# Rescheduling of the two router fronts: own PSUM bank for the router transposes, routing issued earlier before FFN 1, and normalised-row buffers borrowed from the pair buffer in FFN 2

A Trainium2 kernel in raw Bass, reviewed for correctness before it was run.

## The reference

~~~python
import numpy as np
import jax
import jax.numpy as jnp
def _softmax(x, axis=-1):
    return jax.nn.softmax(x, axis=axis)
def _gelu(x):
    return jax.nn.gelu(x, approximate=True)
def _silu(x):
    return jax.nn.silu(x)
def _sigmoid(x):
    return jax.nn.sigmoid(x)
def _layernorm(x, axis=-1, eps=1e-05):
    m = jnp.mean(x, axis=axis, keepdims=True)
    v = jnp.var(x, axis=axis, keepdims=True)
    return (x - m) / jnp.sqrt(v + eps)
def _scatter_add(tgt, idx, src, axis=0):
    return tgt.at[idx].add(src)
def _segment_sum(src, seg, n):
    return jax.ops.segment_sum(src, seg, n)
kernel_name = 'mk_macaron_d1_jaxref_r8_a52be8'
def setup_inputs(seed: int=0):
    np.random.seed(seed)
    _w = jnp.asarray
    def _L0_attn_setup():
        import jax, jax.numpy as jnp
        import numpy as np
        E = 256
        H = 3
        key = jax.random.key(seed)
        ks = jax.random.split(key, 6)
        B, N = (4, 256)
        x = jax.random.normal(ks[0], (B, N, E), dtype=jnp.float32)
        Wq = jax.random.normal(ks[1], (H, E, E), dtype=jnp.float32) * 0.02
        Wk = jax.random.normal(ks[2], (H, E, E), dtype=jnp.float32) * 0.02
        Wv = jax.random.normal(ks[3], (H, E, E), dtype=jnp.float32) * 0.02
        fc_w = jax.random.normal(ks[4], (E, E), dtype=jnp.float32) * 0.02
        fc_b = jax.random.normal(ks[5], (E,), dtype=jnp.float32) * 0.02
        return {'x': x, 'Wq': Wq, 'Wk': Wk, 'Wv': Wv, 'fc_w': fc_w, 'fc_b': fc_b}
    _L0_attn_in = _L0_attn_setup()
    def _L0_ffn_setup():
        import jax, jax.numpy as jnp
        import numpy as np
        B, S, H = (1, 128, 256)
        F = 128
        E = 16
        K = 2
        NS = 1
        ROUTE_SCALE = 1.0
        key = jax.random.key(seed)
        ks = jax.random.split(key, 8)
        def w(k, shape, fan_in):
            return jax.random.normal(k, shape, jnp.float32) * fan_in ** (-0.5)
        return {'hidden_states': jax.random.normal(ks[0], (B, S, H), jnp.float32), 'gate_w': w(ks[1], (H, E), H), 'expert_bias': jnp.zeros((E,), jnp.float32), 'shared_gate_w': w(ks[2], (H, F * NS), H), 'shared_up_w': w(ks[3], (H, F * NS), H), 'shared_down_w': w(ks[4], (F * NS, H), F * NS), 'experts_gate_up': w(ks[5], (E, H, 2 * F), H), 'experts_down': w(ks[6], (E, F, H), F)}
    _L0_ffn_in = _L0_ffn_setup()
    _d = {'L0_attn_x': _L0_attn_in['x'], 'L0_attn_Wq': _L0_attn_in['Wq'], 'L0_attn_Wk': _L0_attn_in['Wk'], 'L0_attn_Wv': _L0_attn_in['Wv'], 'L0_attn_fc_w': _L0_attn_in['fc_w'], 'L0_attn_fc_b': _L0_attn_in['fc_b'], 'L0_ffn_gate_w': _L0_ffn_in['gate_w'], 'L0_ffn_expert_bias': _L0_ffn_in['expert_bias'], 'L0_ffn_shared_gate_w': _L0_ffn_in['shared_gate_w'], 'L0_ffn_shared_up_w': _L0_ffn_in['shared_up_w'], 'L0_ffn_shared_down_w': _L0_ffn_in['shared_down_w'], 'L0_ffn_experts_gate_up': _L0_ffn_in['experts_gate_up'], 'L0_ffn_experts_down': _L0_ffn_in['experts_down']}
    _x0 = _d['L0_attn_x']
    _d['L0_attn_x'] = jax.random.normal(jax.random.fold_in(jax.random.key(seed), 1), (4, 512, 256), dtype=_x0.dtype)
    del _x0
    return _d
def reference(L0_attn_x, L0_attn_Wq, L0_attn_Wk, L0_attn_Wv, L0_attn_fc_w, L0_attn_fc_b, L0_ffn_gate_w, L0_ffn_expert_bias, L0_ffn_shared_gate_w, L0_ffn_shared_up_w, L0_ffn_shared_down_w, L0_ffn_experts_gate_up, L0_ffn_experts_down):
    def _L0_attn_ref(x, Wq, Wk, Wv, fc_w, fc_b):
        import jax, jax.numpy as jnp
        import numpy as np
        E = 256
        H = 3
        Q = jnp.einsum('bne,hde->hbnd', x, Wq)
        K = jnp.einsum('bne,hde->hbnd', x, Wk)
        V = jnp.einsum('bne,hde->hbnd', x, Wv)
        scale = 1.0 / jnp.sqrt(jnp.float32(E))
        scores = jnp.einsum('hbnd,hbmd->hbnm', Q, K) * scale
        w = jax.nn.softmax(scores, axis=2)
        attn = jnp.einsum('hbnm,hbmd->hbnd', w, V)
        mean = jnp.mean(attn, axis=0)
        return mean @ fc_w.T + fc_b
    def _L0_ffn_ref(hidden_states, gate_w, expert_bias, shared_gate_w, shared_up_w, shared_down_w, experts_gate_up, experts_down):
        import jax, jax.numpy as jnp
        import numpy as np
        B, S, H = (1, 128, 256)
        F = 128
        E = 16
        K = 2
        NS = 1
        ROUTE_SCALE = 1.0
        b, s, h = hidden_states.shape
        x = hidden_states.reshape(-1, h)
        T = x.shape[0]
        router_logits = (x @ gate_w).astype(jnp.float32)
        scores = jax.nn.sigmoid(router_logits)
        _, selected = jax.lax.top_k(scores + expert_bias[None, :], K)
        top_scores = jnp.take_along_axis(scores, selected, axis=1)
        top_scores = top_scores / (top_scores.sum(-1, keepdims=True) + 1e-20)
        top_scores = top_scores * ROUTE_SCALE
        shared = jax.nn.silu(x @ shared_gate_w) * (x @ shared_up_w) @ shared_down_w
        comb = jnp.zeros((T, E), jnp.float32).at[jnp.arange(T)[:, None], selected].add(top_scores)
        routed = jnp.zeros_like(x)
        for e in range(E):
            gu = x @ experts_gate_up[e]
            g, u = jnp.split(gu, 2, axis=-1)
            routed = routed + comb[:, e:e + 1] * (jax.nn.silu(g) * u @ experts_down[e])
        return (shared + routed).reshape(b, s, h)
    x = L0_attn_x
    x = x + 0.5 * _L0_ffn_ref(_layernorm(x, axis=-1), L0_ffn_gate_w, L0_ffn_expert_bias, L0_ffn_shared_gate_w, L0_ffn_shared_up_w, L0_ffn_shared_down_w, L0_ffn_experts_gate_up, L0_ffn_experts_down)
    x = x + _L0_attn_ref(_layernorm(x, axis=-1), L0_attn_Wq, L0_attn_Wk, L0_attn_Wv, L0_attn_fc_w, L0_attn_fc_b)
    x = x + 0.5 * _L0_ffn_ref(_layernorm(x, axis=-1), L0_ffn_gate_w, L0_ffn_expert_bias, L0_ffn_shared_gate_w, L0_ffn_shared_up_w, L0_ffn_shared_down_w, L0_ffn_experts_gate_up, L0_ffn_experts_down)
    return x
_drawn_inputs = setup_inputs
def setup_inputs(seed=0):
    import zlib
    import numpy as np
    out = dict(_drawn_inputs(seed))
    spreads = {'L0_ffn_expert_bias': (0.0, 0.1)}
    factors = {'L0_attn_Wq': 8.0,
     'L0_attn_Wk': 8.0,
     'L0_attn_Wv': 6.719,
     'L0_attn_fc_w': 7.094,
     'L0_attn_fc_b': 4.942}
    for name, (base, spread) in spreads.items():
        noise = np.random.default_rng([zlib.crc32(name.encode()), seed]).standard_normal(out[name].shape)
        drawn = base * np.exp(spread * noise) if base else spread * noise
        out[name] = jnp.asarray(drawn.astype(out[name].dtype))
    for name, factor in factors.items():
        out[name] = (out[name] * factor).astype(out[name].dtype)
    return out
~~~

## The kernel before

This version passed the check below.

Parts that the change does not touch are left out, as marked.

~~~python
from contextlib import ExitStack
import numpy as np
import concourse.bass as bass
from concourse import mybir
F32 = mybir.dt.float32
F32R = mybir.dt.float32r
F16 = mybir.dt.float16
I32 = mybir.dt.int32
U32 = mybir.dt.uint32
ALU = mybir.AluOpType
ACT = mybir.ActivationFunctionType
AX = mybir.AxisListType.X
P = 128
BANK = 512
class Counter:
    def __init__(self, ctx, nc, name):
        self.handle = ctx.enter_context(nc.semaphore(name))
        self.value = 0
    def mark(self, instruction, by=1):
        instruction.then_inc(self.handle, by)
        self.value += by
        return (self, self.value)
def tiles_per_word(experts):
    return 24 // (experts.bit_length() - 1)
def macaron(nc, x_in, w_pack, wq, wk, wv, fc_t, fc_b, gate, bias, pack, out):
    B, N, H = x_in.shape
    T = B * N
    NT = T // P
    TB = N // P
    KH = H // P
    NW = w_pack.shape[0]
    E = NW - 1
    F = P
    HEADS = wq.shape[0]
    TOPK = 2
    PAIRS = 6
    PICKS = 4
    SLOT_TILES = T * TOPK // P + E - 1
    EPS = 1e-5
    WCOLS = KH * 2 * F + H
    GU = 2 * F
    XN_BUFS = 4
    E_BITS = E.bit_length() - 1
    WORDS = pack.shape[1]
    PER_LOAD = tiles_per_word(E)
    Q_SCALE = 1.0 / float(np.sqrt(H))
    x_rows = x_in.rearrange("b (t p) h -> (b t) p h", p=P)
    out_rows = out.rearrange("b (t p) h -> (b t) p h", p=P)
    xn_dram = nc.dram_tensor("xn_dram", (T, H), F32, kind="Internal").ap()
    y_dram = nc.dram_tensor("y_dram", (SLOT_TILES * P, H), F32, kind="Internal").ap()
    pe, act, dve, pool, sp = nc.tensor, nc.scalar, nc.vector, nc.gpsimd, nc.sync
    with ExitStack() as ctx:
        def sbuf(name, shape, dt):
            return ctx.enter_context(nc.sbuf_tensor(name, shape, dt))
# ... lines 55 to 57 left out
        def wait(engine, *tokens):
            for token in tokens:
                if token is None:
                    continue
                sem, value = token
# ... lines 63 to 66 left out
        x_sb = sbuf("x_sb", [P, NT, H], F32)
        w_hi = sbuf("w_hi", [P, NW * WCOLS], F32R)
        w_lo = sbuf("w_lo", [P, NW * WCOLS], F32R)
        a_sp = sbuf("a_sp", [P, 2, HEADS, KH, H], F32R)
        b_sp = sbuf("b_sp", [P, 2, HEADS, KH, H], F32R)
# ... lines 72 to 80 left out
        ident = sbuf("ident", [P, P], F32)
        before = sbuf("before", [P, P], F16)
        ones = sbuf("ones", [P, P], F16)
        fcb_sb = route[:, 6, 0:H]
# ... lines 85 to 91 left out
        pick_tile = sbuf("pick_tile", [P, PICKS, SLOT_TILES + 1], F16)
        stats = sbuf("stats", [P, 3, TB, 6], F32)
        moments = sbuf("moments", [P, NT, 2], F32)
        variance = sbuf("variance", [P, NT], F32)
        rstd = sbuf("rstd", [P, NT], F32)
        columns = sbuf("columns", [P, TB + 2], F32)
        minus_half, tile_start, tile_expert = columns[:, 0:TB], columns[:, TB:TB + 1], columns[:, TB + 1:TB + 2]
        top8 = sbuf("top8", [P, NT, 8], F32)
        top8_at = sbuf("top8_at", [P, NT, 8], U32)
        top_at = sbuf("top_at", [P, TOPK, NT], F32)
        weight = sbuf("weight", [P, TOPK, NT], F32)
        total_w = sbuf("total_w", [P, NT], F32)
        slot = sbuf("slot", [P, TOPK, NT], F32)
        slot_i = sbuf("slot_i", [P, TOPK, NT], I32)
        lane_i = sbuf("lane_i", [P, TOPK, NT], I32)
        tile_i = sbuf("tile_i", [P, TOPK, NT], I32)
        tile_f = sbuf("tile_f", [P, TOPK, NT], F32)
        count_i = sbuf("count_i", [P, 2, E], I32)
        ends = sbuf("ends", [P, 2, 2 * E], F32)
        by_expert = sbuf("by_expert", [P, 2, E], F32)
        starts, tile_le = by_expert[:, 0], by_expert[:, 1]
        pack_sb = sbuf("pack_sb", [P, WORDS], F32)
        expert_words = sbuf("expert_words", [1, WORDS], I32)
        gather_at = sbuf("gather_at", [P, SLOT_TILES + 1], U32)
        softmax_row = sbuf("softmax_row", [P, 3, 2, 1], F32)
        row_max, row_sum, row_inv = (softmax_row[:, i] for i in range(3))
        bank = [ctx.enter_context(nc.psum_tensor(f"bank{i}", [P, BANK], F32)) for i in range(8)]
        s_const = counter("s_const")
        s_small = counter("s_small")
        s_fcb = counter("s_fcb")
        s_x = [counter(f"s_x{b}") for b in range(B)]
        s_stage = [counter(f"s_stage{i}") for i in range(4)]
        s_wsplit_hi = counter("s_wsplit_hi")
        s_wsplit_lo = counter("s_wsplit_lo")
        s_wsplit_lo_dve = counter("s_wsplit_lo_dve")
        s_raw = counter("s_raw")
        s_fold = counter("s_fold")
        s_fold_hi = counter("s_fold_hi")
        s_fold_lo = counter("s_fold_lo")
        s_ln = counter("s_ln")
        s_rstd = counter("s_rstd")
        s_xn_out = [counter(f"s_xn_out{i}") for i in range(XN_BUFS)]
        s_t = counter("s_t")
        s_t_hi = counter("s_t_hi")
        s_t_lo = counter("s_t_lo")
        s_router = counter("s_router")
        s_score = counter("s_score")
        s_route = counter("s_route")
        s_rank = counter("s_rank")
        s_pick = counter("s_pick")
        s_pick_pool = counter("s_pick_pool")
        s_inv = counter("s_inv")
        s_row = [counter(f"s_row{i}") for i in range(4)]
        s_xrow = [counter(f"s_xrow{i}") for i in range(4)]
        s_gu = counter("s_gu")
        s_silu = counter("s_silu")
        s_act = counter("s_act")
        s_hT = counter("s_hT")
        s_hT_hi = counter("s_hT_hi")
        s_hT_lo = counter("s_hT_lo")
        s_y = counter("s_y")
        s_y_act = counter("s_y_act")
        s_y_out = [counter(f"s_y_out{i}") for i in range(3)]
        s_pair = [counter(f"s_pair{i}") for i in range(PAIRS)]
        s_res = counter("s_res")
        s_g = counter("s_g")
        s_g_hi = counter("s_g_hi")
        s_g_lo = counter("s_g_lo")
        s_s = counter("s_s")
        s_max = counter("s_max")
        s_exp = counter("s_exp")
        s_e_hi = counter("s_e_hi")
        s_e_lo = counter("s_e_lo")
        s_v = counter("s_v")
        s_inv_sum = counter("s_inv_sum")
        s_v_hi = counter("s_v_hi")
        s_v_lo = counter("s_v_lo")
        s_o = counter("s_o")
        s_out = counter("s_out")
        def three_pass(dst, lhs, rhs, first=True, last=True):
            n = len(lhs)
            for k in range(n):
                for i, (l, r) in enumerate(((0, 0), (0, 1), (1, 0))):
                    m = pe.matmul(dst, lhs[k][l], rhs[k][r], start=(first and k == 0 and i == 0),
                                  stop=(last and k == n - 1 and i == 2), skip_group_check=True)
            return m
        pool.memset(ident[:], 0.0)
        pool.memset(before[:], 1.0)
        pool.memset(minus_half, -0.5)
        pool.iota(expert_no[:], [[1, E]], base=0, channel_multiplier=0, allow_small_or_imprecise_dtypes=True)
# ... lines 182 to 189 left out
        pool.affine_select(out=ident[:], in_=ident[:], compare_op=ALU.not_equal, fill=1.0, base=0,
                           pattern=[[-1, P]], channel_multiplier=1)
        constants = s_const.mark(pool.affine_select(out=before[:], in_=before[:], compare_op=ALU.is_gt, fill=0.0,
                                                    base=0, pattern=[[1, P]], channel_multiplier=-1))
        x_loaded = []
# ... lines 195 to 202 left out
        small_loaded = (s_small, s_small.value)
        weight_ready = [None] * NW
        stages = [buf[:, i * WCOLS:(i + 1) * WCOLS] for buf in (stage, raw) for i in range(2)]
        split_done = [[] for _ in stages]
        def split_weight(n, w):
            i = n % len(stages)
            loaded = weight_loaded[n]
            cols = slice(w * WCOLS, (w + 1) * WCOLS)
# ... lines 211 to 216 left out
            weight_ready[w] = [lo]
            if n + len(stages) < NW:
                load_weight(n + len(stages))
        order = [E] + list(range(E))
        weight_loaded = {}
        def load_weight(n):
            i = n % len(stages)
            wait(sp, *split_done[i])
            weight_loaded[n] = s_stage[i].mark(sp.dma_start(stages[i], w_pack[order[n]]), 16)
        for n in range(len(stages)):
            load_weight(n)
        fold_in_free = []
# ... lines 229 to 231 left out
        def load_fold():
            is_v, head = folds[len(fold_loaded)]
            left, right = (wv[head], fc_t) if is_v else (wq[head], wk[head])
            wait(sp, *fold_in_free)
# ... lines 236 to 238 left out
        def fold():
            if len(folded) == len(folds):
                return
            is_v, head = folds[len(folded)]
            dst, scale = (b_sp, 1.0 / HEADS) if is_v else (a_sp, Q_SCALE)
            wait(pe, fold_loaded[-1], *fold_bank_free)
            for e in range(KH):
                for k in range(KH):
# ... lines 247 to 254 left out
            lo = s_fold_lo.mark(dve.scalar_tensor_tensor(out=dst[:, 1, head], in0=src, scalar=scale,
                                                         in1=dst[:, 0, head].bitcast(F32),
                                                         op0=ALU.mult, op1=ALU.subtract))
            fold_bank_free[:] = [lo]
            folded[(is_v, head)] = [lo]
            if len(fold_loaded) < len(folds):
                load_fold()
        fold_bank_free = []
        folded = {}
        def norm_stats(t, ready):
            wait(dve, ready)
            return s_ln.mark(dve.bn_stats(stats[:, t // TB % 3, t % TB, :], x_sb[:, t, :]))
        def norm_scale(b, measured):
# ... lines 268 to 274 left out
            return s_rstd.mark(pool.tensor_tensor(rstd[:, cols], variance[:, cols], minus_half, ALU.pow))
        xn_bufs = [xn[:, i] for i in range(2)] + [raw[:, at:at + H] for at in (2 * WCOLS, 2 * WCOLS + H)]
        xn_ring = {"at": 0, "size": XN_BUFS}
        xn_free = [[] for _ in xn_bufs]
        def norm_rows(t, scaled):
            i = xn_ring["at"] % xn_ring["size"]
            xn_ring["at"] += 1
            wait(dve, scaled, *xn_free[i])
            xn_free[i] = []
            return i, s_ln.mark(dve.tensor_scalar(xn_bufs[i], x_sb[:, t, :], moments[:, t, 0:1], rstd[:, t:t + 1],
                                                  ALU.subtract, ALU.mult))
        gathers_done = []
        def store_rows(t, i, ready):
            wait(sp, ready, *gathers_done)
            stored = s_xn_out[i].mark(sp.dma_start(xn_dram[t * P:(t + 1) * P, :], xn_bufs[i]), 16)
            xn_free[i].append(stored)
            return stored
        class Ring:
            def __init__(self, places, free):
                self.places, self.free, self.at = places, [list(free) for _ in places], 0
            def users(self):
                return [tok for free in self.free for tok in free]
        def turn(src, ready, ring):
            j = ring.at % len(ring.places)
            ring.at += 1
            n, at = ring.places[j]
            ps = bank[n][:, at:at + KH * P].rearrange("p (k n) -> p k n", k=KH)
            wait(pe, constants, ready, *ring.free[j])
            for k in range(KH):
                m = pe.transpose(ps[:, k, :], src[:, k * P:(k + 1) * P], ident[:])
            return j, ps, s_t.mark(m)
        def split_turned(ring, j, ps, turned, hi_dst, lo_dst, dst_free):
            wait(act, turned, *dst_free)
            hi = s_t_hi.mark(act.copy(hi_dst, ps))
            wait(dve, hi, *dst_free)
            lo = s_t_lo.mark(dve.tensor_tensor(lo_dst, ps, hi_dst.bitcast(F32), ALU.subtract))
            ring.free[j] = [lo]
            return [lo]
        logits_all = bank[7][:, BANK - NT * E:]
        xt32 = [route[:, 4 + i, :].rearrange("p (k n) -> p k n", k=KH) for i in range(2)]
        xt32_free, xt32_full = [[], []], [None, None]
        def router_turn(t, ring, src, ready):
            i = t % 2
            j, ps, turned = turn(src, ready, ring)
            wait(act, turned, *xt32_free[i])
            xt32_full[i] = s_t_hi.mark(act.copy(xt32[i], ps))
            ring.free[j] = [xt32_full[i]]
            return turned
        side_ring = Ring(((7, 0),), [])
        def router(t, before):
            i = t % 2
            wait(pe, xt32_full[i], small_loaded, *side_ring.users(), *before)
            for k in range(KH):
                m = pe.matmul(logits_all[:, t * E:(t + 1) * E], xt32[i][:, k, :], gate_raw[:, k, :],
# ... lines 329 to 338 left out
        PICKERS = [(dve, s_pick), (pool, s_pick_pool), (dve, s_pick), (dve, s_pick)]
        PACKED_AT = (NT + 1) * E + SLOT_TILES + 1
        shift = P.bit_length() - 1
        def step(instruction):
            tok = s_route.mark(instruction)
            wait(dve, tok)
            return tok
        def choose(t0, t1, logits_ready, before):
            n = t1 - t0
            logits = logits_all[:, t0 * E:t1 * E].rearrange("p (t e) -> p t e", t=n)
            wait(act, logits_ready, *before)
            scored = s_score.mark(act.activation(score[:, t0:t1], logits, ACT.Sigmoid))
            side_ring.free[0] = side_ring.free[0] + [scored]
            yield
            wait(dve, scored, small_loaded, constants)
# ... lines 354 to 375 left out
        def assign(chosen, before_rank, routed):
            wait(pe, constants, *chosen, *before_rank)
            for t in range(NT):
                pe.matmul(rank[:, t, :], before[:], choice[:, t, :], start=(t == 0), stop=False,
                          skip_group_check=True)
                m = pe.matmul(rank[:, t + 1:NT + 1, :], ones[:],
# ... lines 382 to 416 left out
            GROUP = PICKS // 2
            for n0 in range(0, len(pairs_of) + GROUP, GROUP):
                for n in range(max(n0 - GROUP, 0), n0):
                    i = n % PICKS
                    wait(pe, made[i])
                    used[i] = s_inv.mark(pe.matmul(index, pick_lane[:, i, :], pick_tile[:, i, :],
                                                   start=(n == 0), stop=(n == len(pairs_of) - 1)))
                for n in range(n0, min(n0 + GROUP, len(pairs_of))):
                    (t, k), i = pairs_of[n], n % PICKS
                    engine, sem = PICKERS[i]
# ... lines 427 to 449 left out
        SHARED, SLOT = "shared", "slot"
        H_LAG, LAG = 3, 4
        def ffn(routed, early, xt_half, ring, before, raw_before, between):
            xt_ring = xT[:, xt_half].rearrange("p s k n -> p (s k n)").rearrange("p (i s k n) -> p i s k n", s=2,
                                                                                 k=KH, n=P)
            row_free = [list(raw_before) for _ in range(4)]
            xt_free, xt_ready = [list(before) for _ in range(3)], [None] * 3
            h_free, h_ready, hT_bank_free = [list(raw_before), list(raw_before)], [None, None], list(before)
            ht_free, gu_free, y_free = [list(before), list(before)], [list(before), list(before)], list(before)
            items = ([(SHARED, t) for t in range(early)] + [(SLOT, j) for j in range(SLOT_TILES)]
                     + [(SHARED, t) for t in range(early, NT)])
# ... lines 461 to 474 left out
            def load_ahead(s):
                while len(loads) < min(s + 4, len(items)):
                    kind, j = items[len(loads)]
                    if len(loads) > s and (stored[j] is None if kind == SHARED else "indexed" not in routed):
                        break
                    loads.append(load(len(loads)))
            def pick_weights(n):
                kind, j = items[n]
                if kind == SHARED:
                    return lambda part, at, size: (w_hi, w_lo)[part][:, E * WCOLS + at:E * WCOLS + at + size]
                wait(pe, routed["experts"])
                if j % PER_LOAD == 0:
                    word["value"] = pe.value_load(expert_words[0:1, j // PER_LOAD:j // PER_LOAD + 1], min_val=0,
                                                  max_val=E ** PER_LOAD - 1)
                base = ((word["value"] >> (E_BITS * (j % PER_LOAD))) & (E - 1)) * WCOLS
                return lambda part, at, size: (w_hi, w_lo)[part][:, bass.ds(base + at, size)]
            def sink(n, y, made):
                kind, j = items[n]
# ... lines 493 to 502 left out
                return copied
            for s in range(len(items) + LAG):
                d, g, v = s - LAG, s - 1, s - H_LAG
                load_ahead(s)
                if 0 <= v < len(items):
                    c = v % 2
                    wait(pe, h_ready[c], *hT_bank_free)
# ... lines 510 to 516 left out
                    hT_bank_free = ht_ready[c] = [lo]
                if s < len(items):
                    j, ps, turned = turn(row_buf[:, s % 4, :], loads[s], ring)
                    row_free[s % 4] = [turned]
                    xt_ready[s % 3] = split_turned(ring, j, ps, turned, xt_ring[:, s % 3, 0], xt_ring[:, s % 3, 1],
                                                   xt_free[s % 3])
                if 0 <= g < len(items):
                    c = g % 2
                    if g == 0:
                        weights[0] = pick_weights(0)
                        wait(pe, *weight_ready[E])
                    if g == early:
                        for w in range(NW):
                            wait(pe, *weight_ready[w])
                    wait(pe, *xt_ready[g % 3], *gu_free[c])
# ... lines 532 to 540 left out
                    gu_free[c] = [h_ready[c]]
                    if g + 1 < len(items):
                        weights[g + 1] = pick_weights(g + 1)
                if d >= 0:
# ... lines 545 to 552 left out
                between(s, s >= early + SLOT_TILES - 1 + LAG)
            gathers_done[:] = list(last_row.values())
            return [*y_free, *hT_bank_free, *gu_free[0], *gu_free[1], *ht_free[0], *ht_free[1], *ring.users(),
                    *xt_free[0], *xt_free[1], *xt_free[2], *h_free[0], *h_free[1], *row_free[0], *row_free[1],
                    *row_free[2], *row_free[3]]
        y_stores = [[], [], []]
        pairs_read = []
        pair_buf = stage[:].rearrange("p (i h) -> p i h", i=PAIRS)
        pair_free = [[] for _ in range(PAIRS)]
        def gather_pair(t, routed):
            toks = []
            for k in range(TOPK):
                i = (t * TOPK + k) % PAIRS
                wait(pool, routed["slots"], *[s for ss in y_stores for s in ss], *pair_free[i],
                     *[tok for done in split_done for tok in done])
                toks.append(s_pair[i].mark(pool.indirect_dma_start(
                    pair_buf[:, i, :], None, y_dram,
                    bass.IndirectOffsetOnAxis(ap=slot_i[:, k, t:t + 1].bitcast(U32), axis=0)), 16))
            pairs_read.extend(toks)
            del pairs_read[:-PAIRS]
            return toks
        def combine(t, toks, routed, ready):
            for k in range(TOPK):
                i = (t * TOPK + k) % PAIRS
                wait(dve, toks[k], ready, routed["weights"])
                ready = s_res.mark(dve.scalar_tensor_tensor(
                    out=x_sb[:, t, :], in0=pair_buf[:, i, :], scalar=weight[:, k, t:t + 1], in1=x_sb[:, t, :],
                    op0=ALU.mult, op1=ALU.add))
                pair_free[i] = [ready]
            return ready
        def run(generator):
            for _ in generator:
                pass
        residual = [x_loaded[t // TB] for t in range(NT)]
        stored, logit = [None] * NT, [None] * NT
        measured, scaled = [None] * NT, [None] * B
        splits = iter(enumerate(order))
        def next_split():
            for n, w in splits:
                split_weight(n, w)
                break
        def measure(b):
            for t in range(b * TB, (b + 1) * TB):
                measured[t] = norm_stats(t, residual[t])
            scaled[b] = norm_scale(b, measured)
        def ffn_front(b, ring, before):
            rows = {}
            for q in range(TB + 2):
                if q >= 2:
                    router(b * TB + q - 2, before)
                if 1 <= q <= TB:
                    i, done = rows.pop(q - 1)
                    xn_free[i].append(router_turn(b * TB + q - 1, ring, xn_bufs[i], done))
                if q < TB:
                    rows[q] = norm_rows(b * TB + q, scaled[b])
                    stored[b * TB + q] = store_rows(b * TB + q, *rows[q])
                yield
        def routing(routed, picked, before_rank):
            yield from assign(picked, before_rank, routed)
            yield from gate_weights(routed)
        def choose_into(picked, b0, b1, before):
            for got in choose(b0 * TB, b1 * TB, logit[b1 * TB - 1], before):
                yield
            picked.append(got)
        routed1, picked1, pairs = {}, [], {}
        def front1():
            measure(0)
            yield
            for b in range(B):
                if b + 1 < B:
                    measure(b + 1)
                    yield
                yield from ffn_front(b, side_ring, [])
                if b == B - 2:
                    yield from choose_into(picked1, 0, B - 1, [])
            yield from choose_into(picked1, B - 1, B, [])
            yield from routing(routed1, picked1, fold_bank_free)
        attn_in = [None] * NT
        xt_batch_free = [[], []]
        fcb = {}
        def attn_front(b):
            AHEAD = 2
            for q in range(TB + AHEAD):
                if q >= AHEAD:
                    t = b * TB + q - AHEAD
                    residual[t] = combine(t, pairs[t], routed1, residual[t])
                    measured[t] = norm_stats(t, residual[t])
                if q < TB:
                    pairs[b * TB + q] = gather_pair(b * TB + q, routed1)
                if q == TB + AHEAD - 1:
                    scaled[b] = norm_scale(b, measured)
                yield
            rows = {}
            for q in range(TB + 1):
                t = b * TB + q
                if q > 0:
                    i, done = rows.pop(q - 1)
                    cols = slice((q - 1) * P, q * P)
                    j, ps, turned = turn(xn_bufs[i], done, side_ring)
                    attn_in[t - 1] = split_turned(side_ring, j, ps, turned, xT[:, b % 2, 0, :, cols],
                                                  xT[:, b % 2, 1, :, cols], xt_batch_free[b % 2])
                    xn_free[i].append(turned)
                if q < TB:
                    rows[q] = norm_rows(t, scaled[b])
                    wait(dve, rows[q][1], fcb["loaded"])
                    residual[t] = s_res.mark(dve.tensor_tensor(x_sb[:, t, :], x_sb[:, t, :], fcb_sb, ALU.add))
                yield
        r1, a0 = front1(), attn_front(0)
        EARLY1 = NT // 2
        PER1, FOLD_EVERY = 7, 16
        next(r1)
        next(r1)
        for _ in range(NW):
            next_split()
            next(r1)
        def between1(s, gathering):
            if s < EARLY1:
                for _ in range(PER1):
                    next(r1, None)
                if s == EARLY1 - 1:
                    run(r1)
                    fold_in_free[:] = [routed1["weights"]]
                    load_fold()
                    wait(sp, routed1["slots"])
                    fcb["loaded"] = s_fcb.mark(sp.dma_start(fcb_sb, fc_b), 16)
            elif s % (2 if gathering else FOLD_EVERY) == 1:
                fold()
            if gathering:
                next(a0, None)
        ring = Ring(((0, 0), (1, 0)), [])
        xn_ring["size"] = 2
        raw_users = [tok for toks in split_done[2:] + xn_free[2:] for tok in toks]
        ffn1_users = ffn(routed1, EARLY1, 1, ring, [], raw_users, between1)
        for _ in range(2 * HEADS):
            fold()
        run(a0)
        e32 = raw[:, 0:2 * N].rearrange("p (i n) -> p i n", i=2)
        S_BANKS, G_BANKS, V_BANK, O_BANKS = (0, 1), (2, 6), 3, (4, 5)
        y1_stored = [tok for toks in y_stores for tok in toks]
        g_bank_free, g_free = [list(ffn1_users), list(ffn1_users)], []
        s_free = [list(ffn1_users), list(ffn1_users)]
        v_bank_free, o_free = list(ffn1_users), list(ffn1_users)
        e_free, v_free = [list(ffn1_users), list(ffn1_users)], [[], []]
        e32_free = [ffn1_users + y1_stored, ffn1_users + y1_stored]
        xn_ring["size"] = XN_BUFS
        xn_free[2:] = [ffn1_users + y1_stored, ffn1_users + y1_stored]
        g_made, g_ready = [None, None], [None, None]
        units = [(b, h, m) for b in range(B) for h in range(HEADS) for m in range(TB)]
        scores_done, pv_ready = {}, {}
        def make_g(b, h, f):
            wait(pe, *[tok for t in range(b * TB, (b + 1) * TB) for tok in attn_in[t]], *folded[(False, h)],
                 *g_bank_free[f])
            lhs = [[a_sp[:, part, h, k, f * P:(f + 1) * P] for part in range(2)] for k in range(KH)]
            rhs = [[xT[:, b % 2, part, k, :] for part in range(2)] for k in range(KH)]
            g_made[f] = s_g.mark(three_pass(bank[G_BANKS[f]][:], lhs, rhs))
# ... lines 708 to 727 left out
        def attn_exp(u, mx):
            i = u % 2
            wait(act, mx, *e32_free[i])
            ex = s_exp.mark(act.activation(e32[:, i, :], bank[S_BANKS[i]][:], ACT.Exp, bias=row_max[:, i, :],
                                           accum_out=row_sum[:, i, :]))
            s_free[i] = [ex]
            return ex
        def attn_split(u, ex):
# ... lines 736 to 741 left out
            lo = s_e_lo.mark(pool.tensor_tensor(e_sp[:, i, 1, :], e32[:, i, :], e_sp[:, i, 0, :].bitcast(F32),
                                                ALU.subtract))
            e32_free[i] = [lo]
            return iv, lo
        def attn_values(u, iv, e_lo):
# ... lines 747 to 764 left out
        def mix(u):
            b, h, m = units[u]
            i = u % 2
            first, last = (h == 0 and m == 0), (h == HEADS - 1 and m == TB - 1)
            wait(pe, *pv_ready[u], *(o_free if first else []))
            for q in range(TB):
                dst = bank[O_BANKS[q // 2]][:, (q % 2) * H:(q % 2 + 1) * H]
                lhs = [[e_sp[:, i, part, q * P:(q + 1) * P] for part in range(2)]]
                rhs = [[v_sp[:, i, part, :] for part in range(2)]]
                mm = three_pass(dst, lhs, rhs, first=(first and q % 2 == 0), last=last)
            done = s_o.mark(mm)
            e_free[i], v_free[i] = [done], [done]
# ... lines 777 to 779 left out
        def attn_out(b, done):
# ... lines 781 to 786 left out
            o_free = [residual[t]]
        routed2, picked2 = {}, []
        PER_BATCH = HEADS * TB
        U = len(units)
        def previous_front(b):
            yield
            yield
            measure(b - 1)
            yield
            yield from ffn_front(b - 1, side_ring, [])
            if b == B - 1:
                yield from choose_into(picked2, 0, b, [routed1["weights"]])
        for f in range(KH):
            make_g(0, 0, f)
            split_g_hi(f)
            split_g_lo(f)
        mixed = 0
        sides = []
        for u in range(U):
            if True:
                b, h, m = units[u]
                if h == 0 and m == 0:
                    sides = [attn_front(b + 1)] if b + 1 < B else []
                    if b > 0:
                        sides.append(previous_front(b))
                nxt = units[u + 1] if (m == TB - 1 and u + 1 < U) else None
                if m == 0 and mixed < u - 1:
                    mixed = mix(mixed)
                if nxt:
                    for f in range(KH):
                        make_g(nxt[0], nxt[1], f)
                attn_scores(u)
                if nxt:
                    g_free = [scores_done[u]]
                    split_g_hi(0)
                mx = attn_max(u)
                if nxt:
                    split_g_hi(1)
                    split_g_lo(0)
                    split_g_lo(1)
                ex = attn_exp(u, mx)
                if mixed < u - 1:
                    mixed = mix(mixed)
                iv, e_lo = attn_split(u, ex)
                vmade = attn_values(u, iv, e_lo)
                if u % PER_BATCH == PER_BATCH - 1:
                    xt_batch_free[b % 2] = [vmade, scores_done[u]]
                for side in sides:
                    next(side, None)
                if b == B - 1 and u % PER_BATCH > 7:
                    next(sides[-1], None)
        while mixed < U:
            mixed = mix(mixed)
        for side in sides:
            run(side)
        attention_done = [*o_free, *xt_batch_free[0], *xt_batch_free[1], *s_free[0], *s_free[1], *v_bank_free,
                          *g_bank_free[0], *g_bank_free[1]]
        xn_ring["size"] = 2
        EARLY2, PER2 = 12, 3
        def front2():
            measure(B - 1)
            yield
            yield from ffn_front(B - 1, side_ring, attention_done)
            yield from choose_into(picked2, B - 1, B, [routed1["weights"]])
            yield from routing(routed2, picked2, attention_done)
        tail = {}
        def tail2():
            AHEAD = 2
            for t in range(NT + AHEAD):
                if t < NT:
                    pairs[t] = gather_pair(t, routed2)
                if t >= AHEAD:
                    q = t - AHEAD
                    ready = combine(q, pairs[q], routed2, residual[q])
                    wait(sp, ready)
                    tail["stored"] = s_out.mark(sp.dma_start(out_rows[q], x_sb[:, q, :]), 16)
                yield
        r2, t2 = front2(), tail2()
        for _ in range(4):
            next(r2)
        def between2(s, gathering):
            if s < EARLY2:
                for _ in range(PER2):
                    next(r2, None)
                if s == EARLY2 - 1:
                    run(r2)
            if gathering:
                next(t2, None)
        ring = Ring(((0, 0), (1, 0)), attention_done)
        ffn(routed2, EARLY2, 0, ring, attention_done, [*e32_free[0], *e32_free[1], *xn_free[2], *xn_free[3]], between2)
        run(t2)
        wait(sp, tail["stored"])
def kernel(L0_attn_x, L0_attn_Wq, L0_attn_Wk, L0_attn_Wv, L0_attn_fc_w, L0_attn_fc_b, L0_ffn_gate_w,
           L0_ffn_expert_bias, L0_ffn_shared_gate_w, L0_ffn_shared_up_w, L0_ffn_shared_down_w,
           L0_ffn_experts_gate_up, L0_ffn_experts_down):
    import concourse.bacc as bacc
    from concourse.bass_utils import run_bass_kernel_spmd
    shared_gu = np.concatenate([L0_ffn_shared_gate_w, L0_ffn_shared_up_w], axis=1)[None]
    gate_up = np.concatenate([L0_ffn_experts_gate_up, shared_gu])
    down = np.concatenate([L0_ffn_experts_down, np.asarray(L0_ffn_shared_down_w)[None]])
    nw, hidden, gu = gate_up.shape
    gate_up = gate_up.reshape(nw, hidden // P, P, gu).transpose(0, 2, 1, 3).reshape(nw, P, -1)
    arrays = {
        "x": L0_attn_x,
        "w_pack": np.concatenate([gate_up, down], axis=2),
        "wq": L0_attn_Wq,
        "wk": L0_attn_Wk,
        "wv": L0_attn_Wv,
        "fc_t": np.asarray(L0_attn_fc_w).T,
        "fc_b": np.broadcast_to(np.asarray(L0_attn_fc_b), (P, hidden)),
        "gate": L0_ffn_gate_w,
        "bias": np.broadcast_to(np.asarray(L0_ffn_expert_bias), (P, nw - 1)),
    }
    experts, per = nw - 1, tiles_per_word(nw - 1)
    tile = np.arange(P)[:, None]
    words = np.arange(-(-(L0_attn_x.shape[0] * L0_attn_x.shape[1] * 2 // P + experts - 1) // per))[None]
    arrays["pack"] = np.where(tile // per == words, float(experts) ** (tile % per), 0.0).astype(np.float32)
    arrays = {f"in_{k}": np.ascontiguousarray(v) for k, v in arrays.items()}
    nc = bacc.Bacc("TRN2", target_bir_lowering=False, num_devices=1)
    args = [nc.dram_tensor(k, v.shape, mybir.dt.from_np(v.dtype), kind="ExternalInput").ap() for k, v in arrays.items()]
    out = nc.dram_tensor("out", arrays["in_x"].shape, F32, kind="ExternalOutput").ap()
    macaron(nc, *args, out)
    result = run_bass_kernel_spmd(nc, [arrays], core_ids=[0])
    return result.results[0]["out"]
~~~

## The change

In `front1` and `front2` the router front gets its own transpose slot in PSUM bank 6, so its transposes there no longer take turns with logit matmuls and attention transposes in bank 7. Before FFN 1, the whole front, the expert choice and much of the routing are issued alongside the weight splits, which lets the early shared part shrink from eight tiles to six. Before FFN 2, the last batch's front and the unfinished choice of the first three batches move into the FFN loop. That front keeps four row buffers by borrowing two idle slots of `pair_buf`, each with a fresh DMA semaphore.

~~~diff
--- before.py
+++ after.py
@@ -129,9 +129,9 @@
         s_fold_hi = counter("s_fold_hi")
         s_fold_lo = counter("s_fold_lo")
         s_ln = counter("s_ln")
         s_rstd = counter("s_rstd")
-        s_xn_out = [counter(f"s_xn_out{i}") for i in range(XN_BUFS)]
+        s_xn_out = [counter(f"s_xn_out{i}") for i in range(XN_BUFS + 2)]
         s_t = counter("s_t")
         s_t_hi = counter("s_t_hi")
         s_t_lo = counter("s_t_lo")
         s_router = counter("s_router")
@@ -597,13 +597,15 @@
             scaled[b] = norm_scale(b, measured)
         def ffn_front(b, ring, before):
             rows = {}
             for q in range(TB + 2):
-                if q >= 2:
+                if q >= 2 and ring is side_ring:
                     router(b * TB + q - 2, before)
                 if 1 <= q <= TB:
                     i, done = rows.pop(q - 1)
                     xn_free[i].append(router_turn(b * TB + q - 1, ring, xn_bufs[i], done))
+                if q >= 2 and ring is not side_ring:
+                    router(b * TB + q - 2, before)
                 if q < TB:
                     rows[q] = norm_rows(b * TB + q, scaled[b])
                     stored[b * TB + q] = store_rows(b * TB + q, *rows[q])
                 yield
@@ -614,20 +616,19 @@
             for got in choose(b0 * TB, b1 * TB, logit[b1 * TB - 1], before):
                 yield
             picked.append(got)
         routed1, picked1, pairs = {}, [], {}
+        front_ring = Ring(((6, 0),), [])
         def front1():
             measure(0)
             yield
             for b in range(B):
                 if b + 1 < B:
                     measure(b + 1)
                     yield
-                yield from ffn_front(b, side_ring, [])
-                if b == B - 2:
-                    yield from choose_into(picked1, 0, B - 1, [])
-            yield from choose_into(picked1, B - 1, B, [])
-            yield from routing(routed1, picked1, fold_bank_free)
+                yield from ffn_front(b, front_ring, [])
+            yield from choose_into(picked1, 0, B, [])
+            yield from routing(routed1, picked1, front_ring.users())
         attn_in = [None] * NT
         xt_batch_free = [[], []]
         fcb = {}
         def attn_front(b):
@@ -657,14 +658,15 @@
                     wait(dve, rows[q][1], fcb["loaded"])
                     residual[t] = s_res.mark(dve.tensor_tensor(x_sb[:, t, :], x_sb[:, t, :], fcb_sb, ALU.add))
                 yield
         r1, a0 = front1(), attn_front(0)
-        EARLY1 = NT // 2
-        PER1, FOLD_EVERY = 7, 16
+        EARLY1 = 6
+        PRE1, PER1, FOLD_EVERY = 50, 3, 16
         next(r1)
         next(r1)
-        for _ in range(NW):
-            next_split()
+        for n in range(PRE1):
+            if NW * (n + 1) // PRE1 > NW * n // PRE1:
+                next_split()
             next(r1)
         def between1(s, gathering):
             if s < EARLY1:
                 for _ in range(PER1):
@@ -826,32 +828,38 @@
                     split_g_lo(1)
                 ex = attn_exp(u, mx)
                 if mixed < u - 1:
                     mixed = mix(mixed)
+                next(sides[0], None)
                 iv, e_lo = attn_split(u, ex)
                 vmade = attn_values(u, iv, e_lo)
                 if u % PER_BATCH == PER_BATCH - 1:
                     xt_batch_free[b % 2] = [vmade, scores_done[u]]
-                for side in sides:
-                    next(side, None)
+                if len(sides) > 1:
+                    next(sides[1], None)
                 if b == B - 1 and u % PER_BATCH > 7:
                     next(sides[-1], None)
         while mixed < U:
             mixed = mix(mixed)
-        for side in sides:
-            run(side)
         attention_done = [*o_free, *xt_batch_free[0], *xt_batch_free[1], *s_free[0], *s_free[1], *v_bank_free,
                           *g_bank_free[0], *g_bank_free[1]]
-        xn_ring["size"] = 2
-        EARLY2, PER2 = 12, 3
+        xn_raw_free = xn_free[2] + xn_free[3]
+        xn_bufs[2:] = [pair_buf[:, i, :] for i in range(2)]
+        xn_free[2:] = [list(pair_free[i]) for i in range(2)]
+        s_xn_out[2:] = s_xn_out[4:]
+        EARLY2, PER2 = 12, 4
+        front_ring.free[0] = attention_done
         def front2():
             measure(B - 1)
             yield
-            yield from ffn_front(B - 1, side_ring, attention_done)
+            yield from ffn_front(B - 1, front_ring, attention_done)
+            yield from sides[0]
             yield from choose_into(picked2, B - 1, B, [routed1["weights"]])
-            yield from routing(routed2, picked2, attention_done)
+            yield from routing(routed2, picked2, front_ring.users())
         tail = {}
         def tail2():
+            for i in range(2):
+                pair_free[i] += xn_free[2 + i]
             AHEAD = 2
             for t in range(NT + AHEAD):
                 if t < NT:
                     pairs[t] = gather_pair(t, routed2)
@@ -861,10 +869,8 @@
                     wait(sp, ready)
                     tail["stored"] = s_out.mark(sp.dma_start(out_rows[q], x_sb[:, q, :]), 16)
                 yield
         r2, t2 = front2(), tail2()
-        for _ in range(4):
-            next(r2)
         def between2(s, gathering):
             if s < EARLY2:
                 for _ in range(PER2):
                     next(r2, None)
@@ -872,9 +878,9 @@
                     run(r2)
             if gathering:
                 next(t2, None)
         ring = Ring(((0, 0), (1, 0)), attention_done)
-        ffn(routed2, EARLY2, 0, ring, attention_done, [*e32_free[0], *e32_free[1], *xn_free[2], *xn_free[3]], between2)
+        ffn(routed2, EARLY2, 0, ring, attention_done, [*e32_free[0], *e32_free[1], *xn_raw_free], between2)
         run(t2)
         wait(sp, tail["stored"])
 def kernel(L0_attn_x, L0_attn_Wq, L0_attn_Wk, L0_attn_Wv, L0_attn_fc_w, L0_attn_fc_b, L0_ffn_gate_w,
            L0_ffn_expert_bias, L0_ffn_shared_gate_w, L0_ffn_shared_up_w, L0_ffn_shared_down_w,
~~~

## The check

The check is the build for the chip, then a run in the instruction-level simulator with its race detector on. The run must end, and the outputs must be finite and agree with the reference within bounds. The ways it can end:

A. it passes
B. a data race: two accesses to the same memory (SBUF, PSUM or DRAM) that nothing orders, a PSUM bank conflict among them
C. a semaphore race: a wait that different increments can meet, or an increment or clear that is not ordered with a wait and can change what the wait sees
D. deadlock or hang: instructions wait on each other for ever, whether the build finds the cycle, the simulator stops, or the run times out
E. NaN or inf turns up in an output or on the way
F. wrong values: finite, but they differ from the reference by more than the check allows
G. a read of memory that was never written or still holds another tile's data, or an access out of bounds
H. the build refuses the kernel: no space, an operand or instruction that the hardware rules do not allow, or a check of the builder such as low-precision accumulation
I. the chip stops the program with an error

## The review, before the run

**Bank 6.** `front_ring = Ring(((6, 0),), [])` puts PE transposes in columns 0 to 255, which ACT reads through `act.copy(xt32[i], ps)`.
- Each `turn` waits for `ring.free[j]`, the previous copy.
- Rank matmuls receive `front_ring.users()`, evaluated after the last front, so they wait for copy 15. Their `start=(t == 0)` clears the whole bank's written-bits, so leftover transposes do not matter.
- Folds load behind `routed1["weights"]`, later still.
- Attention uses bank 6 through `G_BANKS`. `front_ring.free[0] = attention_done` contains `g_bank_free[1]`.
- FFN 2's bank numbers are hidden. The transpose ring takes 0 and 1; two gate/up banks, one hT and one y fit 2 to 5. The old `before_rank` arguments agree with rank and fold sharing bank 6.

**Bank 7.** Router matmuls still wait for `side_ring.users()`. At b=3, `previous_front` gets 12+4=16 steps. Nine reach the end of its front, and the tenth issues the sigmoid and adds `scored` to the side ring. Router 12 in `front2` therefore waits for that read. In FFN 1, the first attention transpose also waits for `scored`.

**xt32, two slots.** In the new order, trip q issues turn q-1 and then router q-2. Turn q-1 overwrites the slot read by router q-3, issued one trip earlier. Router q-2 reads the other parity. This is safe across batches because the slot is `t % 2` and the tile number `t` runs on over all batches.

**Row buffers, FFN 1.** The front reaches its last yield at 1+3+4·6=28, and 52 steps run before the ring shrinks to two. All 16 rows have therefore recorded store and transpose tokens when `raw_users` is built, and `xn_free[2:]` holds those of the last rows in slots 2 and 3.

**Row buffers, FFN 2.** `xn_raw_free` is captured before replacement and passed as `raw_before`.
- Slots 2 and 3 become `pair_buf` 0 and 1. Their last gathers are pairs 30 and 31 (t=15), and `pair_free` holds those combine reads.
- Four rows over four slots use each slot once.
- `tail2` adds the store and transpose tokens to `pair_free` at its first step. That is s=12+47-1+4=62, after `run(r2)` at s=11.

**DMA semaphores.** `s_xn_out[2:] = s_xn_out[4:]` leaves counters 0, 1, 4 and 5. Counters 4 and 5 each carry one DMA. On the others, a store is issued only after `norm_rows` has waited for the earlier one. Old tokens keep their own counter object.

**FFN bounds.** EARLY1=6 still covers tiles 0 to 3, which `attn_front(0)` combines during gathering. Gathering has 11 trips (s=56 to 66), matching its 11 yields. `run(r1)` at s=5 precedes the first slot item at s=6. EARLY2=12 needs only rows stored during attention, and tiles 12 to 15 come after the slots.

**Attention order.** `attn_front(b+1)` still makes 11 steps before `make_g` needs `attn_in` at unit 11. It writes the xT half freed by batch b-1. `measure(b-1)` runs at unit 2, after `attn_out` at unit 1.

**Deadlock.** Every wait names a token from an instruction issued earlier in the Python order, so in-order queues cannot form a cycle.

**Bare `next(r1)`.** 52 steps need at least 24 yields after the fronts. The pick loop has 17 groups, with choose, rank and weights on top. The old budgets (75 and 40 steps) suggest over 30.

**Numerics.** The arithmetic is the same. A choice over 16 tiles fills exactly the 256 logit columns.

**Least trust.** The tail of `choose(0, 12)` may now run after `ffn_front(3)`, which rewrites `xt32` in `route[:, 4]` and `route[:, 5]`. If choose kept temporaries there, they would be lost. Score, biased score and two one-hots need four slots. `fcb_sb` in slot 6 waits for `routed1["slots"]`, which suggests that slots 4 to 6 are scratch for `assign`, after the routers. The definitions are hidden, so this remains an inference.

Chances: A 85%, B 6%, C 2%, D 1%, E 0.5%, F 2.5%, G 1%, H 1.5%, I 0.5%.

Forecast: A.

## The result

The version passed the check.

## Which parts matter

Each of these was run through the same check:

- the change without its part at lines 133 to 601 (from `s_xn_out = [counter(f"s_xn_out{i}") for i in range(XN_BUFS)]`) of the kernel before: was refused by the build ("IndexError: list index out of range /   line 876, in between2: next(r2, None) /   line 854, in front2: yield from ffn_front(B - 1, front_ring, attention_done)")

## Why

The version passed, so no access lacked an order that the race detector demands. The lines below show what supplies the order in the riskiest places.

**Row buffers in FFN 2.** The ring now stays at four slots. Slots 2 and 3 can no longer lie in `raw`, since `ffn` is handed that space through `raw_before`.
- `xn_raw_free = xn_free[2] + xn_free[3]` saves the old users of the raw slots before the lists are replaced, and the `ffn` call passes it on.
- `xn_bufs[2:] = [pair_buf[:, i, :] for i in range(2)]` moves the slots. `xn_free[2:] = [list(pair_free[i]) for i in range(2)]` makes the first write wait for the combine that last read them. For t=15, (15·2+k) % 6 gives slots 0 and 1.
- `pair_free[i] += xn_free[2 + i]` stands inside the body of `tail2`, so it runs at the first `next(t2, None)`, at s = 12+47-1+4 = 62. `run(r2)` at s=11 has by then issued the last store and transpose. Run where `t2` is created, the line would have copied lists without those tokens. Whether another chain of waits would still cover the gathers was not run.

**Store semaphores.** `s_xn_out[2:] = s_xn_out[4:]` gives the moved slots fresh counters. The new free lists no longer hold the old raw stores, so with counters 2 and 3 kept `norm_rows` would not itself wait for the previous store on the same counter. That variant was not run.

The run that was made left out the two extra counters and the new condition on the first `router` call in `ffn_front`. With four counters, `s_xn_out[4:]` is empty and the assignment shortens the list to two. The build then stopped with "IndexError: list index out of range", reached from `yield from ffn_front(B - 1, front_ring, attention_done)`. The innermost frame is not printed. `s_xn_out[i]` in `store_rows` with i of 2 or 3 fits, as `xn_bufs` and `xn_free` still hold four entries.

**Bank 6.** Each `turn` on `front_ring` waits for `ring.free[j]`, which `router_turn` sets to its `act.copy(xt32[i], ps)`. `routing(routed1, picked1, front_ring.users())` evaluates its last argument after the last front, so `assign` waits for the last copy. Before FFN 2, `front_ring.free[0] = attention_done` brings in `*g_bank_free[1]`, the users of bank 6 as `G_BANKS[1]`. Without it the first transpose would hold no direct wait on those reads; the score matmuls might still order it. This was not run.

**Bank 7.** `choose` adds `scored` to `side_ring.free[0]`, and `router` waits for `*side_ring.users()`. The sigmoid over the first twelve tiles is issued at step 10 of `previous_front(3)`, which gets 12+4 = 16 steps, so later router matmuls wait for that read.

**Early steps.** 17 splits spread over 50 steps are all issued, since 17·50//50 = 17 and no step adds more than one. The front needs 1+3+24 = 28 yields, fewer than the 52 steps taken, so `raw_users` holds the store and transpose tokens of the last rows in slots 2 and 3. The transpose of row 15 comes at step 27, so fewer than 27 steps would have left tokens out of that list. The bare `next(r1)` would raise at an exhausted generator; since the build ended, `front1` has at least 52 yields.

**Not settled.** The left-out run died in the build and says nothing about the order of `router` and `router_turn`. Which slots of `route` hold the temporaries of `choose` is not shown; the pass says only that running its tail after the last front did no harm. No timing is shown.

## On a chip

The Trainium skill's PSUM page says that the hardware does not arbitrate when two engines meet in one bank and quadrant, and that colliding reads mostly return wrong data, so the orders for banks 6 and 7 must also hold under the chip's own timing. No chip run and no timing is shown, so neither that nor any gain from the new schedule is established.

## The review in hindsight

The forecast was right. The deciding step was following both sides of the buffer move: "`xn_raw_free` is captured before replacement and passed as `raw_before`", and the count that puts the first step of `tail2` at s=62, after `run(r2)` at s=11. The semaphore paragraph also counted correctly that the slice leaves counters 0, 1, 4 and 5. The left-out run bears on that same place: without the extra counters the build stopped in the last front.

One argument was weak. On the bare `next(r1)` it reasoned that "The old budgets (75 and 40 steps) suggest over 30." A step budget followed by `run(r1)` sets no lower bound on the yields, because `next(r1, None)` tolerates an exhausted generator. The yields in question lie in lines left out, so the review could not count them, and only the finished build settles the point.

The place it trusted least, the tail of `choose` after the last front, did no harm. It was marked as an inference and given little weight.

## What to carry to other kernels

When a change moves a ring slot to other memory, check that the old memory's users are saved before the lists are replaced, that the new slot inherits the users of the memory it borrows, and that the borrowed memory gets the new users back before its owner returns. Check the length of every per-slot list together with the ring size: here, without the extra counters, the build stopped on a list index. Where a wait is for one DMA alone of several in flight, give each its own semaphore, since the Trainium skill's DMA page reports that two sharing one can satisfy a wait before the first has landed. Where generators carry the schedule, count the step at which each line really runs.
